# A change to a kernel

A Trainium2 kernel in raw Bass. Each change is traced through the code before it is run; then its result is given, and at the end why.

## The inputs

The reference program's inputs, by name, type and shape:

~~~text
x: float32 [1250, 768]
src: int32 [20000]
dst: int32 [20000]
L0_gnn_W1: float32 [768, 768]
L0_gnn_att_src1: float32 [768]
L0_gnn_att_dst1: float32 [768]
L0_gnn_b1: float32 [768]
L0_gnn_W2: float32 [768, 768]
L0_gnn_att_src2: float32 [768]
L0_gnn_att_dst2: float32 [768]
L0_gnn_b2: float32 [768]
L1_gnn_W1: float32 [768, 2048]
L1_gnn_a1_src: float32 [4, 512]
L1_gnn_a1_dst: float32 [4, 512]
L1_gnn_b1: float32 [2048]
L1_gnn_W2: float32 [2048, 768]
L1_gnn_a2_src: float32 [1, 768]
L1_gnn_a2_dst: float32 [1, 768]
L1_gnn_b2: float32 [768]
~~~

## The kernel

This version passes the check below. Parts that the changes do not touch are left out, as marked.

~~~python
import concourse.bass as bass
from concourse import mybir
from contextlib import ExitStack
N, E, D, HEADS, HID = 1250, 20000, 768, 4, 512
T = 125
NT = N // T
PAIRS = NT // 2
KD = D // 128
KH = HID // 128
HALF = D // 2
CP = 2 * T
# ... lines 12 to 18 stand in the diff
HW0, HW1 = D + 2, HID + 2
NATT = 3 + HEADS
LAST = NATT - 1
def gnn(nc, x, src, dst, W1a, s1a, d1a, b1a, W2a, s2a, d2a, b2a, W1b, s1b, d1b, b1b, W2b, s2b, d2b, b2b, out):
    f32, f32r, bf16, f16 = mybir.dt.float32, mybir.dt.float32r, mybir.dt.bfloat16, mybir.dt.float16
    i32, u16 = mybir.dt.int32, mybir.dt.uint16
    ALU, ACT, AX = mybir.AluOpType, mybir.ActivationFunctionType, mybir.AxisListType
    ctx = ExitStack()
    with ctx:
        def sb(name, shape, dt):
            return ctx.enter_context(nc.sbuf_tensor(name, shape, dt))
        def sem(name):
            return ctx.enter_context(nc.semaphore(name))
        def pair(name):
            return [sem(name + "0"), sem(name + "1")]
        mask_dram = nc.dram_tensor("mask_dram", (N, N), bf16).ap()
        h2_dram = nc.dram_tensor("h2_dram", (N, D), f32).ap()
        x1_dram = nc.dram_tensor("x1_dram", (N, D), f32).ap()
        CT = sb("CT", [128, NT * N], u16)
        mask = sb("mask", [128, 2, N], bf16)
        tr_hi = sb("tr_hi", [128, 2, KD, T], f32r)
        tr_lo = sb("tr_lo", [128, 2, KD, T], f32r)
        nat = sb("nat", [128, 2, D], f32)
        hb = sb("hb", [128, 2 * NT * HW0], f32r)
        ring = sb("ring", [128, 2, D], f32)
        P = sb("P", [128, NT, CP], f32)
        p_hi = sb("p_hi", [128, 2, NT, T], f32r)
        p_lo = sb("p_lo", [128, 2, NT, T], f32r)
        prow = sb("prow", [128, 2, CP], f32)
        arow = sb("arow", [128, N], f32)
        attv = sb("attv", [128, 2, D], f32)
        wb = sb("wb", [128, 2 * KD * (HID + AC) + KH * (D + 2)], f32r)
        stage = sb("stage", [128, 2, D], f32)
        junk = sb("junk", [128, D], f32)
        brow = sb("brow", [128, D], f32)
        ident = sb("ident", [128, 128], f32)
        ones = sb("ones", [128, T], f32)
        wc_raw = sb("wc_raw", [128, KD * (2 + AC)], f32)
        acol = sb("acol", [128, 3, NT, 2 * HEADS], f32)
        mtile = sb("mtile", [128, 2], f32)
        started = sb("started", [128, 4], f32)
        wct = sb("wct", [128, 2], f32)
        M = sb("M", [128, NT], f32)
        asc = sb("asc", [128, 2, NT], f32)
        pc = sb("pc", [128, 4, 2], f32)
# ... lines 64 to 69 stand in the diff
        h1_hi = hb[:, 0:NT * HW1].rearrange("p (s f) -> p s f", f=HW1)
        h1_lo = hb[:, NT * HW1:2 * NT * HW1].rearrange("p (s f) -> p s f", f=HW1)
        TAIL = 2 * NT * HW1
        WA, WB, WC = KD * (D + 2), KD * (HID + AC), KH * (D + 2)
        w0_hi = wb[:, 0:WA].rearrange("p (k f) -> p k f", f=D + 2)
        w0_lo = wb[:, WA:2 * WA].rearrange("p (k f) -> p k f", f=D + 2)
        w1_hi = wb[:, 0:WB].rearrange("p (k f) -> p k f", f=HID + AC)
        w1_lo = wb[:, WB:2 * WB].rearrange("p (k f) -> p k f", f=HID + AC)
        w2_hi = wb[:, 2 * WB:2 * WB + WC].rearrange("p (k f) -> p k f", f=D + 2)
        w2_lo = hb[:, TAIL:TAIL + WC].rearrange("p (k f) -> p k f", f=D + 2)
        CT3 = CT[:, :].rearrange("p (s d) -> p s d", d=N)
        flatP = P[:, :, :].rearrange("p s d -> p (s d)")
        iota = flatP[:, 0:625].bitcast(f16)
        flat_stage = stage[:, :, :].rearrange("p u f -> p (u f)")
        oh_src = [t.bitcast(f16) for t in (flatP[:, 625:1250], flatP[:, 1250:1875], flat_stage[:, 0:625], flat_stage[:, 625:1250],
                                           brow[:, 0:625])]
        oh_dst = [flat_stage[:, 1250 + 63 * q:1250 + 63 * (q + 1)].bitcast(f16) for q in range(CH)] + [brow[:, 625:688].bitcast(f16)]
        zeros = flatP[:, 2001:2064].bitcast(f16)
        ecol = ring[:, 0, 0:2 * CH * NS].rearrange("p (q c) -> p q c", q=2 * CH)
        edge = ring[:, 1, 0:64]
        selfcol = ring[:, 1, 64:64 + NT]
        C = [arow[:, :], attv[:, :, :].rearrange("p n f -> p (n f)")[:, 0:N]]
# ... lines 92 to 101 left out
        s_edges, s_x_const, s_conv, s_const = sem("s_edges"), sem("s_x_const"), sem("s_conv"), sem("s_const")
# ... lines 103 to 105 left out
        s_cev, s_mk, s_mst, s_ctr, s_ctev = sem("s_cev"), sem("s_mk"), pair("s_mst"), sem("s_ctr"), sem("s_ctev")
# ... lines 107 to 123 left out
        def ky(j): return KH if head(j) is not None else KD
        def tb(j): return 0 if j == 0 else 2 * NT + 2 * NT * head(j)
        def tg(j): return tb(j) + NT
        def ob(j): return {0: 0, 1: 2 * NT, LAST: 3 * NT + 2 * NT * HEADS}[j] if head(j) is None else 3 * NT + 2 * NT * head(j)
        def og(j): return ob(j) + (NT if h_phase(j) else 0)
        def ahead(j): return j > 2 and j != LAST
# ... lines 130 to 147 left out
        RAW1 = 2 * KD
        def att1(g):
            event("W1b_att%d" % g, W1b, KD, 0, HID * g, HID, att=(s1b, d1b, g), raw=lambda c: RAW1 + AC * c + 2 * g)
        event("W1a", W1a, KD, 0, 0, D, w0_hi, w0_lo, (s1a, d1a, None))
        att1(1)
        event("W2a_att", W2a, KD, 0, 0, D, att=(s2a, d2a, None), raw=lambda c: 2 * c)
        att1(2)
        event("W2a", W2a, KD, 0, 0, D, w0_hi, w0_lo)
        att1(3)
        att1(0)
        for g in range(HEADS):
            event("W1b%d" % g, W1b, KD, 0, HID * g, HID, w1_hi, w1_lo)
# ... lines 160 to 210 left out
        def _(sp):
# ... lines 212 to 233 left out
            def bias(j):
# ... lines 235 to 241 left out
            def mask_load(j, i, u):
                if not (isinstance(i, int) and j == 0 and i == 0):
                    sp.wait_ge(s_mx, NT * j + 2 * i + u - 1)
                sp.dma_start(mask[0:T, u, :], mask_dram[rows(i, u), :]).then_inc(s_ml[u], 16)
            for c in range(KD):
                chunk("W1a", c // 2, c % 2)
            for t in range(NT):
                sp.wait_ge(s_mk, t + 1)
                sp.dma_start(mask_dram[T * t:T * (t + 1), :], mask[0:T, t % 2, :]).then_inc(s_mst[t % 2], 16)
            for u in range(2):
                sp.wait_ge(s_mst[u], 16 * PAIRS)
# ... lines 253 to 266 left out
            for j in range(NATT):
                def in_h(i):
                    for u in range(2):
                        if ahead(j):
# ... lines 271 to 273 left out
                def in_g(i):
                    for u in range(2):
                        if not ahead(j) and not (isinstance(i, int) and i == PAIRS - 1):
# ... lines 277 to 281 left out
                for u in range(2):
                    if not ahead(j):
                        mask_load(j, 0, u)
                if j in FINAL:
                    for t in range(4):
                        load_back(j, t)
                bias(j)
                if j in FINAL:
                    for t in range(4, NT - 2):
                        load_back(j, t)
                if j == 0:
                    for c in range(KD):
                        chunk("W2a", c // 2, c % 2)
                pairs(sp, in_g, lambda: vectors_before_loop("G", j))
            for u in range(2):
                sp.wait_ge(s_hst[u], 16 * (1 + HEADS) * PAIRS)
                sp.wait_ge(s_xst[u], 16 * 2 * PAIRS)
        @block.gpsimd
        def _(pool):
            g = nc.gpsimd
            g.memset(ident[:, :], 0.0).then_inc(s_iota, 1)
# ... lines 303 to 308 stand in the diff
            g.iota(edge[:, 0:NT], pattern=[[T, NT]], base=0, channel_multiplier=0, allow_small_or_imprecise_dtypes=True)
            g.iota(edge[:, 10:11], pattern=[[1, 1]], base=-NS, channel_multiplier=1, allow_small_or_imprecise_dtypes=True)
            g.iota(edge[:, 11:12], pattern=[[1, 1]], base=1, channel_multiplier=1, allow_small_or_imprecise_dtypes=True)
            pool.wait_ge(s_iota, 2)
            g.affine_select(out=ident[:, :], in_=ident[:, :], compare_op=ALU.not_equal, fill=1.0, base=0,
                            pattern=[[-1, 128]], channel_multiplier=1)
            g.affine_select(out=edge[0:NT, 20:30], in_=edge[0:NT, 20:30], compare_op=ALU.is_gt, fill=0.0, base=0,
                            pattern=[[1, NT]], channel_multiplier=-1).then_inc(s_const, 1)
            def load_tile(srcd, j, i, u):
                t = tb(j) + 2 * i + u
                if not (j == 0 and isinstance(i, int) and i == 0):
                    if not (j == 2 and isinstance(i, int) and i == 0):
                        pool.wait_ge(s_tr, 2 * (t - 1))
                pool.dma_start(nat[0:T, u, :], srcd[rows(i, u), :]).then_inc(s_nat[u], 16)
            def h2_load(j, i, u):
                pool.wait_ge(s_hst[u], 16 * (hst(j) + i))
                pool.dma_start(ring[0:T, u, :], h2_dram[rows(i, u), :]).then_inc(s_rl[u], 16)
            def h2_store(j, i, u):
                pool.wait_ge(s_h2ev, h2b(j) + 2 * i + u + 1)
                pool.dma_start(h2_dram[rows(i, u), :], ring[0:T, u, :]).then_inc(s_hst[u], 16)
            for u in range(2):
                load_tile(x, 0, 0, u)
            for j in range(NATT):
                f = NT * (j == LAST)
                if h_phase(j):
# ... lines 334 to 339 left out
                    def step(i):
                        for u in range(2):
                            if isinstance(i, int) and i == PAIRS - 1 and ahead(j + 1):
# ... lines 343 to 347 left out
                else:
# ... lines 349 to 355 left out
                    def finish(i):
                        for u in range(2):
# ... lines 358 to 361 left out
                            g.tensor_tensor(rstd[0:T, u, 1:2], col[0:T, u, 3:4], rstd[0:T, u, 0:1], ALU.mult).then_inc(s_pow, 1)
                            last = isinstance(i, int) and i == PAIRS - 1
                            if not last:
# ... lines 365 to 376 left out
        def _(act):
            a = nc.scalar.activation
            def chunk(key, h, q):
# ... lines 380 to 388 left out
                a(o, stage[:, q or 0, 0:ev["width"]], ACT.Copy).then_inc(s_whi, 1)
# ... lines 390 to 398 left out
            def transposed(t, u, K, func, rounds=(0, 1)):
                n = K // 2
                for r in rounds:
                    act.wait_ge(s_tr, 2 * t + r + 1)
                    if r == 0 and not (isinstance(t, int) and t < 2):
                        act.wait_ge(s_tuse, t - 1)
                    a(tr_hi[:, u, n * r:n * (r + 1), :], ps_t[:, 0:n * T].rearrange("p (k n) -> p k n", n=T), func)\
                        .then_inc(s_thi, 1)
            def h_tile(j, i, u):
                t = tb(j) + 2 * i + u
                w = hw(j)
                h = h0_hi if w == D else h1_hi
                act.wait_ge(s_tuse, t + 1)
                if w == D:
                    o = h[0:T, tile_of(i, u), 0:D].rearrange("p a (b f) -> p (a b) f", b=2)
                    a(o, ps_o[0:T, 2 * u:2 * u + 2, 0:HALF], ACT.Copy).then_inc(s_hhi, 1)
                else:
                    o = h[0:T, tile_of(i, u), 0:w].rearrange("p a (b f) -> p (a b) f", b=2)
                    a(o, ps_o[0:T, 2 * u:2 * u + 2, 0:w // 2], ACT.Copy).then_inc(s_hhi, 1)
            def row(j, k):
# ... lines 419 to 421 left out
                a(arow[0:T, T * t0:T * (t0 + n)], ps_h2[0:T, rr % 2, 0:T * n], ACT.Copy).then_inc(s_rev, 1)
            def pair_row(j, i):
                act.wait_ge(s_prow, PAIRS * j + i + 1)
                if not (isinstance(i, int) and i == 0 and j == 0):
                    act.wait_ge(s_arg, NT * (PAIRS * j + i))
                a(prow[0:T, :, :], ps_a[0:T, 0:2 * CP].rearrange("p (a c) -> p a c", a=2), ACT.Copy).then_inc(s_prev, 1)
            def exps(j, i, half):
                for s in range(PAIRS * half, PAIRS * (half + 1)):
                    act.wait_ge(s_arg, NT * (PAIRS * j + i) + s + 1)
                    a(P[0:T, s, :], P[0:T, s, :], ACT.Exp, bias=asc[0:T, 1, s:s + 1]).then_inc(s_exp, 1)
            def p_high(j, i, u):
# ... lines 433 to 436 left out
                a(p_hi[0:T, u, :, :], P[0:T, :, T * u:T * (u + 1)], ACT.Copy).then_inc(s_phi, 1)
            def split_high(j, tiles):
                for t in tiles:
# ... lines 440 to 445 left out
                    a(h0_hi[0:T, t, 0:D], back(t), ACT.Copy).then_inc(s_hhi, 1)
            def normalised(j, i, u):
                f = NT * (j == LAST) + 2 * i + u
                act.wait_ge(s_pow, 2 * f + 2)
                a(nat[0:T, u, :], nat[0:T, u, :], ACT.Identity, scale=rstd[0:T, u, 0:1], bias=rstd[0:T, u, 1:2]).then_inc(s_fin, 1)
            def evac(j, i, u):
                n = NT * j + 2 * i + u
                if j in FINAL:
                    f = NT * (j == LAST) + 2 * i + u
                    act.wait_ge(s_mean, f + 1)
                    a(junk[0:T, :], nat[0:T, u, :], ACT.Square, bias=col[0:T, u, 3:4], accum_out=col[0:T, u, 4:5])\
# ... lines 457 to 460 left out
            def aggregate(j):
                if not ahead(j):
                    pair_row(j, 0)
# ... lines 464 to 467 left out
                if j == 0:
                    for c in range(KD):
                        chunk("W2a", c // 2, c % 2)
                func = ACT.Relu if j == 0 else ACT.Copy
                def body(i):
                    peeled = isinstance(i, int)
                    more = not (peeled and i == PAIRS - 1)
                    for u, before in ((0, (i - 1, 1)), (1, (i, 0))):
                        has = not (peeled and i == 0 and u == 0)
                        tt = tg(j) + 2 * before[0] + before[1] if j not in FINAL and has else None
                        if j in FINAL:
                            if not (peeled and i == 0):
                                normalised(j, i - 1, u)
                            if u == 0 and more:
                                pair_row(j, i + 1)
# ... lines 483 to 497 left out
                        if u == 0 and more:
                            pair_row(j, i + 1)
                        if tt is not None:
                            transposed(tt, before[1], ky(j), func, (1,))
                        weights_at(chunk, "G", j, i, u)
                        if u == 0 and more:
                            exps(j, i + 1, 0)
                        if u == 1 and more:
                            p_high(j, i + 1, 0)
                            p_high(j, i + 1, 1)
                pairs(act, body, lambda: free_before_loop("G", j))
                if j in FINAL:
                    normalised(j, PAIRS - 1, 0)
                evac(j, PAIRS - 1, 1)
                if j in FINAL:
                    normalised(j, PAIRS - 1, 1)
                if j not in FINAL:
                    transposed(tg(j) + NT - 1, 1, ky(j), func)
            def counts_out(t):
                for r, (t0, n) in enumerate(ROUNDS):
                    rr = 3 * t + r
# ... lines 519 to 526 stand in the diff
                act.wait_ge(s_cdone, t + 1)
# ... lines 528 to 533 stand in the diff
                    for r in range(2):
                        transposed(tb(j), 0, KD, ACT.Copy, (r,))
                        if ahead(j):
                            row(j, r)
                    if ahead(j):
                        row(j, 2)
# ... lines 540 to 552 stand in the diff
                            else:
                                h_tile(j, i, u)
                                if not ahead(j) and isinstance(i, int) and i == PAIRS - 1 and u == 1:
                                    row(j, 0)
                    pairs(act, body)
                    if not ahead(j):
                        row(j, 1)
                        row(j, 2)
                else:
                    split_high(j, range(EARLY))
                    for k in range(3):
                        row(j, k)
                    split_high(j, range(EARLY, NT))
                aggregate(j)
        @block.vector
        def _(dve):
            v = nc.vector
            def chunk(key, h, q, half=None):
                ev = EV[key]
                w, c, u = ev["width"], number(ev, h, q), q or 0
                g = ev["first"] + c
                at = (lambda t, a, b: t[:, c, a:b]) if isinstance(h, int) else \
                     (lambda t, a, b: t[:, bass.ds(c, 1), a:b].rearrange("p a f -> p (a f)"))
                if ev["att"] and half != 1:
                    dve.wait_ge(s_att, 32 * (ev["att_first"] + 1))
                    for n in range(2):
# ... lines 579 to 586 left out
                        v.tensor_tensor_reduce(out=junk[:, 0:w], in0=stage[:, u, 0:w], in1=attv[:, n, 0:w], scale=1.0, scalar=0.0,
                                               op0=ALU.mult, op1=ALU.add, accum_out=wct[:, n:n + 1]).then_inc(s_wcol, 1)
                if half == 0:
                    return
                if ev["hi"] is not None:
                    dve.wait_ge(s_whi, ev["hi_first"] + c + 1)
                    ins = v.tensor_tensor(at(ev["lo"], 0, w), stage[:, u, 0:w], at(ev["hi"], 0, w).bitcast(f32), ALU.subtract)
                if ev["att"]:
# ... lines 595 to 598 left out
                    else:
                        v.tensor_copy(at(ev["hi"], w, w + 2), wct[:, :]).then_inc(s_wcs, 1)
                        dve.wait_ge(s_wcs, ev["own_first"] + c + 1)
                        ins = v.tensor_tensor(at(ev["lo"], w, w + 2), wct[:, :], at(ev["hi"], w, w + 2).bitcast(f32), ALU.subtract)
                ins.then_inc(s_wlo, 1)
            def columns(hi, lo, w, raw, n, last, count):
                dve.wait_ge(s_wlo, done(last))
                r = wc_raw[:, raw:raw + KD * n].rearrange("p (k c) -> p k c", c=n)
                v.tensor_copy(hi[:, :, w:w + n], r).then_inc(s_hcol, 1)
                dve.wait_ge(s_hcol, count + 1)
                v.tensor_tensor(lo[:, :, w:w + n], r, hi[:, :, w:w + n].bitcast(f32), ALU.subtract).then_inc(s_hcol, 1)
            def low(t, u, K, relu, rounds=(0, 1)):
                n = K // 2
                for r in rounds:
# ... lines 613 to 616 left out
                    if relu:
                        v.scalar_tensor_tensor(out=o, in0=p, scalar=0.0, in1=h, op0=ALU.max, op1=ALU.subtract)\
                            .then_inc(s_tlo, 1)
                    else:
                        v.tensor_tensor(o, p, h, ALU.subtract).then_inc(s_tlo, 1)
            def h_low(j, i, u):
                w = hw(j)
                dve.wait_ge(s_hhi, hh(j) + 2 * i + u + 1)
                if w == D:
                    def v3(t): return t[0:T, tile_of(i, u), 0:D].rearrange("p a (b f) -> p (a b) f", b=2)
                    v.tensor_tensor(v3(h0_lo), ps_o[0:T, 2 * u:2 * u + 2, 0:HALF], v3(h0_hi).bitcast(f32),
                                    ALU.subtract).then_inc(s_oev, 1)
                else:
                    def v2(t): return t[0:T, tile_of(i, u), 0:w].rearrange("p a (b f) -> p (a b) f", b=2)
                    v.tensor_tensor(v2(h1_lo), ps_o[0:T, 2 * u:2 * u + 2, 0:w // 2], v2(h1_hi).bitcast(f32),
                                    ALU.subtract).then_inc(s_oev, 1)
            def a_cols(j, where, i, u):
# ... lines 634 to 638 left out
                if where == "G" and head(j):
                    v.tensor_tensor(o, o, p, ALU.add)
                else:
                    v.tensor_copy(o, p)
            def diag(j, k):
                rr = NROW * j + k
                t0, n = ROUNDS[k]
                o = flatP[0:T, 500 * k:500 * k + n * T].rearrange("p (n c) -> p n c", c=T)
                if j and k == 0:
                    dve.wait_ge(s_plo, NT * j)
                v.tensor_tensor(o, ident[0:T, 0:T].unsqueeze(1).broadcast_to([T, n, T]),
                                as_of(j)[:, t0:t0 + n].unsqueeze(2).broadcast_to([T, n, T]), ALU.mult).then_inc(s_diag, 1)
            def scaled(j):
                if j:
                    dve.wait_ge(s_arg, NT * PAIRS * j)
                    dve.wait_ge(s_exp, NT * PAIRS * j)
                v.tensor_scalar(asc[0:T, 0, :], as_of(j), 1.0 - SLOPE, None, ALU.mult)
                v.tensor_scalar(asc[0:T, 1, :], as_of(j), SLOPE, None, ALU.mult).then_inc(s_as, 1)
            def maxes(j, i, u):
                n = NT * j + 2 * i + u
                if isinstance(i, int) and i == 0 and u == 0:
                    dve.wait_ge(s_rev, NROW * (j + 1))
# ... lines 661 to 667 stand in the diff
                    v.tensor_copy(M[0:T, tile_of(i, u)], mtile[0:T, u:u + 1]).then_inc(s_mcol, 1)
            def pair_cols(j, i):
                n = 4 * (PAIRS * j + i)
                two = bass.ds(2 * i, 2)
                if ahead(j):
                    dve.wait_ge(s_mcol, NT * (j - 3) + 2 * i + 2)
                    mx = M[0:T, two]
                else:
                    dve.wait_ge(s_mx, NT * j + 2 * i + 2)
                    mx = mtile[0:T, :]
                ad = ad_of(j)[:, two]
                v.tensor_tensor(pc[0:T, 0, :], ad, mx, ALU.add).then_inc(s_pc, 1)
                dve.wait_ge(s_pc, n + 1)
                v.scalar_tensor_tensor(out=pc[0:T, 1, :], in0=pc[0:T, 0, :], scalar=SLOPE, in1=pc[0:T, 0, :], op0=ALU.mult, op1=ALU.max)\
                    .then_inc(s_pc, 1)
                dve.wait_ge(s_pc, n + 2)
                v.tensor_tensor(pc[0:T, 2, :], ad, pc[0:T, 1, :], ALU.subtract).then_inc(s_pc, 1)
                v.scalar_tensor_tensor(out=pc[0:T, 3, :], in0=ad, scalar=SLOPE, in1=pc[0:T, 1, :], op0=ALU.mult, op1=ALU.subtract)\
                    .then_inc(s_pc, 1)
            def pair_diag(j, i):
                n = PAIRS * j + i
                dve.wait_ge(s_pc, 4 * n + 4)
                if isinstance(i, int) and i == 0:
                    dve.wait_ge(s_row, NROW * (j + 1))
                else:
                    dve.wait_ge(s_plo, NT * j + 2 * i)
                v.tensor_tensor(flatP[0:T, 0:2 * CP].rearrange("p (n c) -> p n c", c=T),
                                ident[0:T, 0:T].unsqueeze(1).broadcast_to([T, 4, T]),
                                pc[0:T, 2:4, :].rearrange("p a c -> p (a c)").unsqueeze(2).broadcast_to([T, 4, T]), ALU.mult)\
                    .then_inc(s_pdiag, 1)
            def args(j, i, half):
# ... lines 699 to 702 left out
                for s in range(PAIRS * half, PAIRS * (half + 1)):
                    v.scalar_tensor_tensor(out=P[0:T, s, :], in0=prow[0:T, 0, :], scalar=asc[0:T, 0, s:s + 1],
                                           in1=prow[0:T, 1, :], op0=ALU.add, op1=ALU.max).then_inc(s_arg, 1)
            def counts(j, i, half):
                for s in range(PAIRS * half, PAIRS * (half + 1)):
                    dve.wait_ge(s_exp, NT * (PAIRS * j + i) + s + 1)
                    v.scalar_tensor_tensor(out=P[0:T, s, :], in0=P[0:T, s, :], scalar=1.0,
                                           in1=CT3[0:T, s, bass.ds(i * CP, CP)], op0=ALU.min, op1=ALU.mult).then_inc(s_p, 1)
            def p_low(j, i, u):
                p = NT * j + 2 * i + u
                dve.wait_ge(s_phi, p + 1)
                v.tensor_tensor(p_lo[0:T, u, :, :], P[0:T, :, T * u:T * (u + 1)], p_hi[0:T, u, :, :].bitcast(f32),
                                ALU.subtract).then_inc(s_plo, 1)
            def norm(j, i, u):
# ... lines 717 to 719 left out
                if j >= 2:
                    v.tensor_scalar(col[0:T, u, 0:1], ps_o[0:T, 2 * u + 1, w:w + 1], 1e-16, None, ALU.add).then_inc(s_den, 1)
# ... lines 722 to 732 left out
                v.scalar_tensor_tensor(out=v3(nat[0:T, u, 0:2 * w]), in0=ps_o[0:T, 2 * u:2 * u + 2, 0:w], scalar=col[0:T, u, 1:2],
                                       in1=v3(brow[0:T, 0:2 * w]), op0=ALU.mult, op1=ALU.add).then_inc(s_oev, 1)
            def split_low(j, tiles):
                if j in FINAL:
                    for t in tiles:
                        dve.wait_ge(s_hhi, hh(j) + t + 1)
                        v.tensor_tensor(h0_lo[0:T, t, 0:D], back(t), h0_hi[0:T, t, 0:D].bitcast(f32), ALU.subtract).then_inc(s_split, 1)
            def stage1(j, i, u):
                norm(j, i, u)
                if j in FINAL:
# ... lines 743 to 745 left out
                    v.scalar_tensor_tensor(out=nat[0:T, u, :], in0=nat[0:T, u, :], scalar=1.0, in1=ring[0:T, u, :],
                                           op0=ALU.mult, op1=ALU.add, accum_out=col[0:T, u, 2:3]).then_inc(s_sum, 1)
                    dve.wait_ge(s_sum, f + 1)
                    v.tensor_scalar(col[0:T, u, 3:4], col[0:T, u, 2:3], -1.0 / D, None, ALU.mult).then_inc(s_mean, 1)
            def stage2(j, i, u):
                if j in FINAL:
                    f = NT * (j == LAST) + 2 * i + u
                    dve.wait_ge(s_sq, f + 1)
                    v.tensor_scalar(col[0:T, u, 5:6], col[0:T, u, 4:5], 1.0 / D, EPS, ALU.mult, ALU.add).then_inc(s_var, 1)
                elif head(j) is not None:
                    e = NT * (j - 2) + 2 * i + u
                    dve.wait_ge(s_eexp, e + 1)
                    v.tensor_scalar(junk[0:T, 0:HID], junk[0:T, 0:HID], 1.0, -1.0, ALU.min, ALU.add).then_inc(s_emin, 1)
                    dve.wait_ge(s_emin, e + 1)
                    v.scalar_tensor_tensor(out=nat[0:T, u, 0:HID], in0=nat[0:T, u, 0:HID], scalar=0.0, in1=junk[0:T, 0:HID],
                                           op0=ALU.max, op1=ALU.add).then_inc(s_y, 1)
# ... lines 762 to 764 left out
            def stage4(j, i, u):
# ... lines 766 to 770 left out
                if head(j):
                    dve.wait_ge(s_rl[u], 16 * (rl_head(j) + i + 1))
                    r3 = ring[0:T, u, :].rearrange("p (b f) -> p b f", b=2)
                    v.tensor_tensor(r3, r3, ps_h2[0:T, :, 0:HALF], ALU.add).then_inc(s_h2ev, 1)
# ... lines 775 to 779 left out
            def aggregate(j):
                if not ahead(j):
# ... lines 782 to 784 left out
                    pair_cols(j, 0)
                    pair_diag(j, 0)
# ... lines 787 to 790 left out
                if not ahead(j):
# ... lines 792 to 796 left out
                if j == 0:
                    for c in range(KD):
                        chunk("W2a", c // 2, c % 2)
                    columns(w0_hi, w0_lo, D, 0, 2, "W2a", 0)
                def body(i):
                    peeled = isinstance(i, int)
                    more = not (peeled and i == PAIRS - 1)
                    for u, before, before2 in ((0, (i - 1, 1), (i - 1, 0)), (1, (i, 0), (i - 1, 1))):
                        has = not (peeled and i == 0 and u == 0)
                        if j in FINAL:
                            if u == 0 and more:
                                maxes(j, i + 1, 0)
                                maxes(j, i + 1, 1)
                                pair_cols(j, i + 1)
                                pair_diag(j, i + 1)
# ... lines 812 to 830 left out
                        if u == 0 and more and not ahead(j):
# ... lines 832 to 836 left out
                        if u == 0 and more:
                            if not ahead(j):
                                maxes(j, i + 1, 1)
                            pair_cols(j, i + 1)
                            pair_diag(j, i + 1)
                            if peeled and ahead(j):
# ... lines 843 to 854 left out
                        if u == 1 and more:
                            p_low(j, i + 1, 0)
                            p_low(j, i + 1, 1)
                            if peeled and ahead(j):
# ... lines 859 to 881 left out
            dve.wait_ge(s_const, 1)
            ed = lambda a, b, p=NS: edge[0:p, a:b]
            v.tensor_scalar(ed(30, 40), ed(0, NT), ed(13, 14), None, ALU.is_le)
            v.tensor_scalar(ed(40, 50), ed(0, NT), float(T - 1), ed(12, 13), ALU.add, ALU.is_ge).then_inc(s_prep, 1)
            dve.wait_ge(s_prep, 2)
            v.tensor_tensor(ed(30, 40), ed(30, 40), ed(40, 50), ALU.mult).then_inc(s_prep, 1)
            dve.wait_ge(s_prep, 3)
            v.tensor_scalar(ed(40, 50), ed(30, 40), ed(10, 11), None, ALU.mult)
            v.tensor_scalar(ed(50, 60), ed(30, 40), ed(11, 12), None, ALU.mult).then_inc(s_prep, 1)
            dve.wait_ge(s_etr, 1)
            v.tensor_copy(ecol[0:T], ps_t[0:T, 0:2 * CH * NS].rearrange("p (q c) -> p q c", q=2 * CH)).then_inc(s_ecol, 1)
            dve.wait_ge(s_ltr, 1)
            ps_lim = ps_a
            v.tensor_reduce(out=ed(14, 15, NT), in_=ps_lim[0:NT, 0:NS], axis=AX.X, op=ALU.min)
            v.tensor_reduce(out=ed(15, 16, NT), in_=ps_lim[0:NT, NS:2 * NS], axis=AX.X, op=ALU.max).then_inc(s_prep, 1)
            dve.wait_ge(s_prep, 5)
            v.tensor_scalar(ed(14, 15, NT), ed(14, 15, NT), float(NS), float(NS - 1), ALU.add, ALU.min).then_inc(s_prep, 1)
            dve.wait_ge(s_prep, 6)
            v.scalar_tensor_tensor(out=ed(15, 16, NT), in0=ed(14, 15, NT), scalar=1.0, in1=ed(15, 16, NT), op0=ALU.add, op1=ALU.max)\
                .then_inc(s_prep, 1)
            dve.wait_ge(s_prep, 7)
            v.tensor_tensor(ed(16, 17, NT), ed(15, 16, NT), ed(14, 15, NT), ALU.subtract).then_inc(s_prep, 1)
            dve.wait_ge(s_tabps, 1)
            v.tensor_copy(edge[0:1, 20:30], ps_a[0:1, 192:192 + NT])
            v.tensor_copy(edge[0:1, 30:50], ps_a[0:1, 160:180]).then_inc(s_prep, 1)
            dve.wait_ge(s_prep, 9)
            v.tensor_copy(tab[0:1, 0:2 * NT], edge[0:1, 30:50])
            v.scalar_tensor_tensor(out=tab[0:1, 2 * NT:3 * NT], in0=edge[0:1, 20:30], scalar=float(NS), in1=edge[0:1, 30:40],
                                   op0=ALU.add, op1=ALU.subtract).then_inc(s_tab, 1)
            for c in range(KD):
                chunk("W1a", c // 2, c % 2)
# ... lines 913 to 923 stand in the diff
                hi = dve.value_load(tab[0:1, NT + t:NT + t + 1], min_val=1, max_val=NS)
                sh = dve.value_load(tab[0:1, 2 * NT + t:2 * NT + t + 1], min_val=1, max_val=NS * NT)
                with dve.Fori(lo, hi, 1) as c:
                    for q in range(CH):
                        dve.wait_ge(s_used, CH * (c + sh) + q + 1)
                        v.tensor_scalar(oh_dst[q][0:T, 0:T], iota[0:T, T * t:T * (t + 1)], ecol[0:T, q, bass.ds(c, 1)], None, ALU.is_equal)
                        v.tensor_scalar(oh_src[q][0:T, :], iota[0:T, :], ecol[0:T, CH + q, bass.ds(c, 1)], None, ALU.is_equal)\
                            .then_inc(s_oh, 1)
                if t:
# ... lines 933 to 941 stand in the diff
                        dve.wait_ge(s_agg, 2 * NT)
                        v.memset(h1_hi[0:T, :, HID:HID + 2].bitcast(f32), 1.0)
                        v.memset(h1_lo[0:T, :, HID:HID + 2].bitcast(f32), 0.0).then_inc(s_ones, 1)
                    for r in range(2):
                        if ahead(j):
                            diag(j, r)
                        low(tb(j), 0, KD, False, (r,))
                    if ahead(j):
                        diag(j, 2)
# ... lines 951 to 964 stand in the diff
                            if ahead(j):
                                if last and u == 0:
                                    args(j, 0, 0)
                                if last and u == 1:
                                    args(j, 0, 1)
                                    counts(j, 0, 0)
                                    counts(j, 0, 1)
                                h_low(j, i, u)
                            else:
                                dve.wait_ge(s_hhi, hh(j) + 2 * i + u + 1)
                                a_cols(j, "H", i, u)
                                h_low(j, i, u)
                            weights_at(chunk, "H", j, i, u, (2,))
                            if not ahead(j) and last:
                                diag(j, u)
                    pairs(dve, body)
                    if not ahead(j):
                        dve.wait_ge(s_oev, ob(j) + NT)
                        diag(j, 2)
                else:
# ... lines 985 to 993 left out
        def _(pe):
# ... lines 995 to 1007 left out
            def product(o, K, u, w_hi, w_lo, parts, between={}):
                for k in range(K):
# ... lines 1010 to 1012 left out
                    if k in between:
                        between[k]()
                    if k == K - 1:
                        ins.then_inc(s_tuse, 1)
            def sum_tile(j, i, u, between):
# ... lines 1018 to 1022 left out
                for s in range(NT):
# ... lines 1024 to 1030 left out
                    if s in between:
                        between[s]()
# ... lines 1033 to 1045 left out
            def pair_row(j, i):
                n = PAIRS * j + i
                pe.wait_ge(s_pdiag, n + 1)
                if not (isinstance(i, int) and i == 0 and j == 0):
                    pe.wait_ge(s_prev, n)
                mm(ps_a[0:T, 0:2 * CP], ones[0:T, :], flatP[0:T, 0:2 * CP], start=True, stop=True).then_inc(s_prow, 1)
# ... lines 1052 to 1058 left out
            def next_h(j, i, u, between={}):
# ... lines 1060 to 1070 left out
                product(ps_h2[0:T], ky(j), u, hi, lo, ((0, HALF), (HALF, D + 2)), between)
            pe.sem_inc(s_used, CH * NS + CH)
            pe.wait_ge(s_const, 1)
# ... lines 1074 to 1087 left out
            def transpose_counts(t):
                pe.wait_ge(s_cev, t + 1)
                for r, (t0, n) in enumerate(ROUNDS):
                    if t:
                        pe.wait_ge(s_ctev, 3 * t + r - 2)
                    for q in range(n):
                        ins = nc.tensor.transpose(ps_ct[r][0:T, T * q:T * (q + 1)], C[t % 2][0:T, T * (t0 + q):T * (t0 + q + 1)],
                                                  ident[0:T, 0:T])
                    ins.then_inc(s_ctr, 1)
            for t in range(NT):
# ... lines 1098 to 1100 left out
                if t:
                    pe.wait_ge(s_cev, t)
# ... lines 1103 to 1118 left out
            for j in range(NATT):
                if h_phase(j):
                    hi, lo = (w0_hi, w0_lo) if j == 0 else (w1_hi, w1_lo)
                    w = hw(j) // 2
                    parts = ((0, w), (w, 2 * w + {0: 2, 2: AC}.get(j, 0)))
                    n_nat = 0 if j == 0 else PAIRS * (1 + head(j))
                    def nat_ready(i, u):
                        return lambda: pe.wait_ge(s_nat[u], 16 * (n_nat + i + 1))
                    def h_tile(i, u):
                        t, o = tb(j) + 2 * i + u, ob(j) + 2 * i + u
                        first = isinstance(i, int) and i == 0
                        pe.wait_ge(s_tlo, 2 * t + 2)
                        if first and u == 0:
                            pe.wait_ge(s_wlo, done({0: "W1a"}.get(j, "W1b%d" % (head(j) or 0))))
                            if j == 0:
                                pe.wait_ge(s_cev, NT)
                            else:
                                pe.wait_ge(s_hcol, 4)
                        if not (j == 0 and first):
                            pe.wait_ge(s_oev, o - 1)
                        between = {}
                        if not (isinstance(i, int) and i == PAIRS - 1 and u == 1):
                            nxt = (i, 1) if u == 0 else (i + 1, 0)
# ... lines 1142 to 1148 stand in the diff
                    for r in range(2):
                        transposes(tb(j), 0, KD, nat_ready(0, 0), r)
                        if ahead(j):
                            row(j, r)
                    if ahead(j):
                        row(j, 2)
                    def body(i):
                        h_tile(i, 0)
                        h_tile(i, 1)
                    if ahead(j):
                        pairs(pe, body)
                    else:
                        pairs(pe, body)
                        row(j, 1)
                        row(j, 2)
                        pair_row(j, 0)
                    pe.wait_ge(s_oev, ob(j) + NT)
                else:
                    for k in range(3):
                        row(j, k)
                    pair_row(j, 0)
                pe.wait_ge(s_ones, {0: 1, 1: 1, LAST: 3}.get(j, 2))
                def body(i):
                    peeled = isinstance(i, int)
                    more = not (peeled and i == PAIRS - 1)
                    for u, b in ((0, (i - 1, 1)), (1, (i, 0))):
                        has = j not in FINAL and not (peeled and i == 0 and u == 0)
                        between = {}
                        if has:
                            tt = tg(j) + 2 * b[0] + b[1]
                            between[4] = lambda: transposes(tt, b[1], ky(j), y_ready(j, *b), 0)
                            between[8 if j == 0 else 7] = lambda: transposes(tt, b[1], ky(j), None, 1)
                        if u == 0 and more:
                            between[5 if j in FINAL else 6] = lambda: pair_row(j, i + 1)
                        sum_tile(j, i, u, between)
# ... lines 1184 to 1209 left out
~~~

## The check

Each version is built for the chip and then run in the instruction-level simulator with its race detector on. The run must end, and the outputs must be finite and agree with the reference within bounds. A version can fail by a data race, a semaphore race, a deadlock, NaN or inf, wrong values, a read of memory that it has not written, or a refusal by the build. The simulator fills memory that was never written with NaN and refuses most reads of bytes that still belong to an earlier tile.

## Change 1, to the kernel above

~~~diff
--- before.py
+++ after.py
@@ -12,7 +12,7 @@
 CH = 4
 EC = CH * T
 NS = E // EC
-NEG = -3.0e38
+BIG = 3.0e38
 SLOPE = 0.2
 EPS = 1e-5
 AC = 2 * HEADS
@@ -64,6 +64,7 @@
         col = sb("col", [128, 2, 6], f32)
         rstd = sb("rstd", [128, 2, 2], f32)
         expo = sb("expo", [128, 1], f32)
+        big = sb("big", [128, 1], f32)
         tab = sb("tab", [1, 3 * NT], i32)
         h0_hi = hb[:, 0:NT * HW0].rearrange("p (s f) -> p s f", f=HW0)
         h0_lo = hb[:, NT * HW0:2 * NT * HW0].rearrange("p (s f) -> p s f", f=HW0)
@@ -303,6 +304,7 @@
             g.memset(edge[0:NT, 20:30], 1.0).then_inc(s_iota, 1)
             g.memset(ones[:, :], 1.0)
             g.memset(expo[:, :], -0.5)
+            g.memset(big[:, :], BIG)
             g.memset(zeros[:, :], 0.0)
             g.iota(iota[:, :], pattern=[[1, N]], base=0, channel_multiplier=0, allow_small_or_imprecise_dtypes=True)
             g.iota(selfcol[:, :], pattern=[[T, NT]], base=0, channel_multiplier=1, allow_small_or_imprecise_dtypes=True)
@@ -519,8 +521,14 @@
                     act.wait_ge(s_ctr, rr + 1)
                     a(CT3[0:T, t0:t0 + n, T * t:T * (t + 1)],
                       ps_ct[r][0:T, 0:n * T].rearrange("p (n c) -> p n c", c=T), ACT.Copy).then_inc(s_ctev, 1)
+            def mask_out(t):
+                if t >= 2:
+                    act.wait_ge(s_mst[t % 2], 16 * (t // 2))
+                act.wait_ge(s_cev, t + 1)
+                a(mask[0:T, t % 2, :], C[t % 2][0:T, :], ACT.Relu, scale=-BIG, bias=big[0:T, 0:1]).then_inc(s_mk, 1)
             for c in range(KD):
                 chunk("W1a", c // 2, c % 2)
+            act.wait_ge(s_const, 1)
             for t in range(NT):
                 if t >= 2:
                     act.wait_ge(s_mk, t - 1)
@@ -528,6 +536,7 @@
                 a(C[t % 2][0:T, :], ps_c[0:T, 0:N], ACT.Copy).then_inc(s_cev, 1)
                 if t:
                     counts_out(t - 1)
+                mask_out(t)
             counts_out(NT - 1)
             for j in range(NATT):
                 if h_phase(j):
@@ -540,13 +549,15 @@
                     def body(i):
                         for u in range(2):
                             if not (isinstance(i, int) and i == PAIRS - 1 and u == 1):
-                                transposed(tb(j) + 2 * i + u + 1, 1 - u, KD, ACT.Copy)
+                                transposed(tb(j) + 2 * i + u + 1, 1 - u, KD, ACT.Copy, (0,))
+                                if ahead(j) and isinstance(i, int) and i == PAIRS - 1:
+                                    pair_row(j, 0)
+                                transposed(tb(j) + 2 * i + u + 1, 1 - u, KD, ACT.Copy, (1,))
                             weights_at(chunk, "H", j, i, u)
                             if ahead(j) and isinstance(i, int) and i == PAIRS - 1:
                                 if u == 0:
-                                    pair_row(j, 0)
+                                    h_tile(j, i, u)
                                     exps(j, 0, 0)
-                                    h_tile(j, i, u)
                                 else:
                                     exps(j, 0, 1)
                                     h_tile(j, i, u)
@@ -661,7 +672,7 @@
                 dve.wait_ge(s_ml[u], 16 * (PAIRS * j + i + 1))
                 v.memset(started[0:T, u:u + 1], 0.0)
                 v.tensor_tensor_reduce(out=mask[0:T, u, :], in0=arow[0:T, :], in1=mask[0:T, u, :],
-                                       scale=1.0, scalar=NEG, op0=ALU.add, op1=ALU.max,
+                                       scale=1.0, scalar=-BIG, op0=ALU.subtract, op1=ALU.max,
                                        accum_out=mtile[0:T, u:u + 1]).then_inc(s_mx, 1)
                 if ahead(j):
                     dve.wait_ge(s_mx, n + 1)
@@ -913,11 +924,6 @@
             v.memset(h0_hi[0:T, :, D:D + 2].bitcast(f32), 1.0)
             v.memset(h0_lo[0:T, :, D:D + 2].bitcast(f32), 0.0).then_inc(s_ones, 1)
             dve.wait_ge(s_tab, 1)
-            def from_counts(t):
-                dve.wait_ge(s_cev, t + 1)
-                if t >= 2:
-                    dve.wait_ge(s_mst[t % 2], 16 * (t // 2))
-                v.tensor_scalar(mask[0:T, t % 2, :], C[t % 2][0:T, :], 0.5, NEG, ALU.is_lt, ALU.mult).then_inc(s_mk, 1)
             dve.wait_ge(s_ecol, 1)
             for t in range(NT):
                 lo = dve.value_load(tab[0:1, t:t + 1], min_val=0, max_val=NS - 1)
@@ -933,9 +939,6 @@
                     dve.wait_ge(s_cdone, t)
                 v.tensor_scalar(oh_dst[CH][0:T, 0:T], iota[0:T, T * t:T * (t + 1)], selfcol[0:T, t:t + 1], None, ALU.is_equal)
                 v.tensor_scalar(oh_src[CH][0:T, :], iota[0:T, :], selfcol[0:T, t:t + 1], None, ALU.is_equal).then_inc(s_self, 1)
-                if t:
-                    from_counts(t - 1)
-            from_counts(NT - 1)
             for j in range(NATT):
                 if h_phase(j):
                     if j == 2:
@@ -951,14 +954,14 @@
                         scaled(j)
                     def body(i):
                         for u in range(2):
+                            if ahead(j) and isinstance(i, int) and i == PAIRS - 1 and u == 0:
+                                pair_cols(j, 0)
+                                pair_diag(j, 0)
                             nxt = () if isinstance(i, int) and i == PAIRS - 1 and u == 1 else (0, 1)
                             low(tb(j) + 2 * i + u + 1, 1 - u, KD, False, nxt[0:1])
                             last = isinstance(i, int) and i == PAIRS - 1
                             if ahead(j) and not last:
                                 maxes(j, i, u)
-                            if ahead(j) and last and u == 0:
-                                pair_cols(j, 0)
-                                pair_diag(j, 0)
                             weights_at(chunk, "H", j, i, u, (0,))
                             low(tb(j) + 2 * i + u + 1, 1 - u, KD, False, nxt[1:2])
                             weights_at(chunk, "H", j, i, u, (1,), True)
@@ -1142,7 +1145,7 @@
                             between = {0: lambda: transposes(t + 1, 1 - u, KD, nat_ready(*nxt), 0),
                                        3: lambda: transposes(t + 1, 1 - u, KD, None, 1)}
                         if ahead(j) and isinstance(i, int) and i == PAIRS - 1 and u == 0:
-                            between[4] = lambda: pair_row(j, 0)
+                            between[2] = lambda: pair_row(j, 0)
                         if not ahead(j) and isinstance(i, int) and i == PAIRS - 1 and u == 1:
                             between[4] = lambda: row(j, 0)
                         product(ps_o[0:T, 2 * u:2 * u + 2], KD, u, hi, lo, parts, between)
~~~

### Trace

1. The hunks in order.
 - `NEG` becomes `BIG = 3.0e38`.
 - A new SBUF column `big` of [128, 1] f32 appears.
 - The Pool queue fills `big` by memset before its iotas.
 - ACT gains `mask_out(t)`, a Relu from `C[t % 2]` into `mask[:, t % 2]`, which waits on `s_mst` and `s_cev` and increments `s_mk`. ACT also gains a wait on `s_const`.
 - ACT's H body splits `transposed` into two rounds, puts `pair_row(j, 0)` between them in the last trip, and swaps `h_tile` with `exps(j, 0, 0)`.
 - `maxes` uses `ALU.subtract` with seed `-BIG`.
 - DVE loses `from_counts` and its two calls.
 - DVE's `pair_cols`/`pair_diag` move to the head of the last trip's u = 0.
 - PE's `pair_row` moves from `between[4]` to `between[2]`.

2. Is there space for `big`? Large tensors per partition:
 - CT 25000, mask 5000, tr 12000, nat 6144, hb 61600, ring 6144 make 115888.
 - P 10000, p_hi/p_lo 20000, prow 2000, arow 5000, attv 6144 bring 159032.
 - wb is (6240 + 3080) * 4 = 37280, bringing 196312.
 - stage 6144, junk 3072, brow 3072, ident 512, ones 500, wc_raw 240, acol 960 bring 210812.
 - The ten small ones add 372, giving 211184.

 `big` makes 211188. The Trainium skill's SBUF page gives about 208 KiB usable, 212992 bytes. Rounding every tensor up to 32 bytes would add under 500 bytes, so it still fits.

3. Who writes `big` before `mask_out(0)` reads it? `g.memset(big[:, :], BIG)` stands before the affine_select that carries `.then_inc(s_const, 1)` on the same queue. Each Pool core takes its share of the instructions in order, and completion joins all eight cores, so `s_const >= 1` covers the memset. ACT's `act.wait_ge(s_const, 1)` stands before the t loop. Pool needs nothing from ACT before that increment: its only printed wait there is `s_iota` at 2, met by its own two memsets.

4. Values of the new mask. C = 0 gives Relu(3e38) = 3e38, within bf16 range. C = 1 gives -BIG + BIG, where scale immediate and bias are both the fp32 form of the same constant, hence 0. What about repeated edges? With C = 2, a fused form gives -3e38 and an unfused form gives -inf; at larger C the result is -inf either way. Relu of either is 0, so no inf is stored. `maxes` then forms `arow - mask`: `arow` on an edge, about -3e38 elsewhere, the same as the old `arow + mask`. Seed `-BIG` equals old `NEG`. The two printed uses of `NEG` are both replaced. The numbers agree.

5. `mask_out` in the t loop.
 - t = 0: copy C[0], `s_cev` = 1, then mask slot 0, `s_mk` = 1.
 - t = 1: copy C[1], `counts_out(0)`, mask slot 1, `s_mk` = 2.
 - t = 2: `s_mk >= 1` holds from `mask_out(0)`, so C[0] may be overwritten; PE's transposes of the old C[0] ended before `counts_out(0)` got through `s_ctr`. Then `s_mst[0] >= 16`, which is SP's store of tile 0, issued after `s_mk >= 1`.
 - t = 9: `s_mk >= 8` holds from tiles 0..7; `s_mst[1] >= 64` means stores of 1, 3, 5, 7.

 Could ACT and SP wait on each other? SP reaches its store loop after its W1a chunks, and ACT and DVE consume theirs before the loop. `s_mk` now has ACT as its only incrementer, reaching 10; SP then waits 16 * 5 on both slots. There is no cycle.

6. Which waits left with `from_counts`? DVE dropped `s_cev` up to 10 and `s_mst`. What could DVE now do too early?
 - `mask` is next written by DVE in `maxes`, behind `s_ml`, whose DMA follows SP's waits `s_mst >= 16 * PAIRS` on both slots.
 - `flatP` holds one-hots and iota. `diag(0, u)` overwrites it in the last trip, after `dve.wait_ge(s_hhi, ...)`; that needs ACT's `h_tile`, which needs PE's product, and PE passed `pe.wait_ge(s_cev, NT)` at its first tile. PE had finished with the one-hots by then.
 - `oh_dst[CH]` and `oh_src[CH]` retain `dve.wait_ge(s_cdone, t)`; the ring in the Fori retains `s_used`.
 - `stage` and `brow` refills are partly left out; SP stands behind `s_mst`, and hence behind `s_cev` = 10.

 `arow` is rewritten by ACT itself after its own mask reads, in the t loop behind `act.wait_ge(s_mk, t - 1)` and in `row` behind its wait on `s_row`. `attv`'s loads are in left-out lines; the printed `s_mst` barrier would cover the new reader as it covered the old one.

7. Last H trip of an ahead phase, j = 3, i = 4, u = 0, t = tile 8. PE's product order is now k0, transposes(9, round 0), k1, k2, `pair_row`, k3, transposes(9, round 1), k4, k5 with `s_tuse`.
 - DVE first does `pair_cols(3, 0)`: `s_mcol >= 2`, met by `maxes(3, 0, 0)` and `(3, 0, 1)` in trip 0.
 - `pair_diag` waits `s_pc` from its own queue and `s_row >= NROW * 4`, met since the rows precede the H loop on PE. `s_pdiag` therefore rises without needing this tile's transposes.
 - Then DVE's `low` round 0.
 - PE's `pair_row` needs `s_pdiag >= 16` and `s_prev >= 15`, the latter from earlier phases.
 - ACT: round 0, then `s_prow >= 16` from PE's k2, then round 1, which comes after k3.

 Does PE's round 1 need something behind ACT's `pair_row`? It can need only round 0's evacuations, and ACT's precedes `pair_row` while DVE's follows `pair_diag`. The old position after round 1 on PE would have deadlocked with the new ACT order; the change to `between[2]` matches it.

8. Is anything overwritten early? `pair_diag` writes flatP[0:1000], where the diag matrices stood; `s_row` says PE read them. Earlier P readers ended through `s_plo` at `diag(j, 0)`. `prow` is rewritten after `s_arg >= NT * PAIRS * j`, all earlier args. The `pair_row` matmul still falls within an open `ps_o` product, as k4 did; it writes `ps_a`, a different tensor, with bank layout left out and unchanged.

9. ACT's swap. u = 0: `h_tile` waits `s_tuse` of tile 8, which PE reaches after round 1; `exps(0, 0)` follows. DVE: low round 1, `args(3, 0, 0)`, then `h_low` on `s_hhi`. Args need `prow`, already copied; `h_low` needs `h_tile`, now not held by exps. u = 1: DVE's `args(.., 1)`, counts needing `exps` of both halves, then `h_low`; ACT has `exps(0, 1)` then `h_tile`. The semaphores `s_exp` and `s_hhi` still rise in their own orders. Closed by DVE's args preceding its counts.

10. Weights. ACT's `weights_at` now follows `pair_row`. If DVE's part (0,) waits for ACT's high part, ACT still gets there through PE's round 1, which needs DVE only up to low round 0. No cycle.

11. Weighing. No fault follows from the printed lines. The riskiest new access is ACT's write of `mask[:, t % 2]` while a store may read it, closed by `act.wait_ge(s_mst[t % 2], 16 * (t // 2))`; next is the overflow at repeated edges, closed by Relu. The forecast is that the check passes, with doubt left on the omitted lines.

Verdict before the run: it passes the check (chance of passing: 84 in 100).

### Result

The version produced NaN or inf.

~~~text
NonfiniteError: dt.float32@arow_set:[[1250, 125], [1, 1250]]_scaled_and_biased has 10 nonfinite elements, 0.0063999999999999994%
~~~

## Trying a fix

Step 4 found this overflow, but wrongly let Relu excuse it: the check inspects "scaled_and_biased" before Relu. `arow` is `C[0]`, an even tile; 10 of 125 × 1250 elements is the printed 0.0064%. `BIG` must stay finite times any count, which also covers `attv`.

~~~diff
--- before.py
+++ after.py
@@ -13,5 +13,5 @@
 EC = CH * T
 NS = E // EC
-BIG = 3.0e38
+BIG = 1.0e33
 SLOPE = 0.2
 EPS = 1e-5
~~~

A count cannot exceed 20000 edges plus one self-loop, so the scaled value stays near 2e37 at most, finite in fp32 whether or not the multiply-add is fused. Count one still cancels to zero, and 1e33 still swamps any attention term; self-loops give every row a real maximum. No space or ordering changes. The remaining risk is a fault in the moved pair steps, which this early error could have hidden. Chance of passing: 88 in 100.

The patched version passed the check.

The run confirms that a smaller `BIG` ends the nonfinite error and that the moved pair steps pass with it; the patched version was not run on a chip. The patch cures the overflow and gives up no overlap or part of the change, only masking depth. That 1e33 "swamps any attention term" holds for the data checked; no printed line bounds those terms.

## Why change 1 failed

The deciding rule, that an inf on the way fails though Relu would erase it, comes from the message. Before the change `from_counts` compared with 0.5 first, so only 0 or 1 met `NEG`.

The Trainium skill's ScalarE page gives a single-rounding fused affine, so on a chip doubled edges would have been harmless at 3.0e38; from 3 up the sum overflows there too, and Relu's expected result is 0. On that reading the smaller `BIG` removes an inf that the check refuses, not a wrong value stored on a chip.

The trace in hindsight. Step 4 went wrong where it closed its own overflow with "so no inf is stored". The quoted words hold for what Relu stores, but the step assumed, untested, that only stored values are examined.

The lines that fill `ps_c`, from which `C` is copied, are left out, and the message prints no counts. The 10 elements still point to counts above 1, since counts 0 and 1 give finite values. Step 11 repeated the slip by calling the overflow "closed by Relu".

The space total in step 2 recounts correctly at 211188 bytes, and the order of the last H trip in step 7 is not contradicted: the patched version retains those moved lines and passes.

The closing claim of step 7, that the old place of `pair_row` on PE would have deadlocked, does not follow. By the step's own account PE's round 1 needs only the evacuations of round 0, of which ACT's precedes its `pair_row` and DVE's follows `pair_diag`, so PE would still have reached `between[4]`.

Step 8 also misstates a range: `pair_diag` writes `flatP[0:T, 0:2 * CP]`, which is 500 columns and not 1000. Neither slip bears on the failure.

To carry over. When an affine step scales by a constant near fp32's limit, evaluate scale times input plus bias for the largest input, fused and unfused. An inf there can fail the check even if the following Relu clears it.
